# A change to a kernel

A Trainium2 kernel in raw Bass. Each change is traced through the code before it is run; then its result is given, and at the end why.

## The inputs

From the reference program:

~~~python
kernel_name = 'mk_adaln_d1_jaxref_r8_e18a4b'
~~~

The reference program's inputs, by name, type and shape:

~~~text
L0_attn_x: float32 [2, 1024, 256]
L0_attn_Wq: float32 [256, 256]
L0_attn_Wk: float32 [256, 256]
L0_attn_Wv: float32 [256, 256]
L0_attn_Wg1: float32 [256, 16]
L0_attn_Wg2: float32 [16, 256]
L0_attn_bg2: float32 [256]
L0_attn_Wgate: float32 [256, 256]
L0_attn_norm_w: float32 [16]
L0_attn_Wo: float32 [256, 256]
L0_ffn_gate_w: float32 [8, 256]
L0_ffn_expert_fc1: float32 [8, 176, 256]
L0_ffn_expert_fc2: float32 [8, 176, 256]
L0_ffn_expert_proj: float32 [8, 256, 176]
L0_ffn_shared_fc1: float32 [704, 256]
L0_ffn_shared_fc2: float32 [704, 256]
L0_ffn_shared_proj: float32 [256, 704]
L0_ffn_shared_gate_w: float32 [1, 256]
L0_c: float32 [2, 256]
L0_wmod: float32 [256, 1536]
~~~

## The kernel

This version passes the check below. Parts that the changes do not touch are left out, as marked.

~~~python
from contextlib import ExitStack
import concourse.bass as bass
from concourse import mybir
F32 = mybir.dt.float32
U32 = mybir.dt.uint32
I32 = mybir.dt.int32
ALU = mybir.AluOpType
ACT = mybir.ActivationFunctionType
AX_X = mybir.AxisListType.X
P = 128
BATCH, SEQ, HID = 2, 1024, 256
HEADS, HEAD = 16, 16
CHUNK = 64
# ... lines 14 to 16 left out
NE, TOPK, FE, FS = 8, 2, 176, 704
TOK = BATCH * SEQ
KC = HID // P
NTILE = TOK // P
BLK = 512
NBLK = TOK // BLK
BPB = SEQ // BLK
TPB = BLK // P
CPB = BLK // CHUNK
NPAIR = P // 32
FEH = FE // 2
FTS = (FS + P - 1) // P
ETILES = 40
EGRP = 8
XPAIRS = EGRP // 2
XS_ROWS = ETILES * P
HX = HID + 5
NOWHERE = 1 << 20
X_TOK, X_W0, X_TURN, X_DW, X_EXP = range(HID, HX)
# ... lines 36 to 90 stand in the diff
EARLY_UP = 3
SHARED_PARTS += [("U", NBLK - 1, f) for f in range(EARLY_UP)]
FILL_PLACES = [(4, "gates", 1), (4, "half", 1), (4, "second", 1), (4, "norm", 4), (4, "stats", 2), (4, "ln", 3),
               (4, "transposed", 2), (4, "top2", 1), (4, "scatter", len(SHARED_PARTS))]
FILL = {}
for slot_, place_, n_ in FILL_PLACES:
# ... lines 97 to 103 stand in the diff
              router, e_up, e_down, s_up, s_down, out):
    with ExitStack() as ctx:
        def sb(name, shape, dt=F32):
            return ctx.enter_context(nc.sbuf_tensor(name, shape, dt))
        def ps(name, shape):
            return ctx.enter_context(nc.psum_tensor(name, shape, F32))
        def sem(name):
            return ctx.enter_context(nc.semaphore(name))
        xs_dram = nc.dram_tensor("xs_sorted", (XS_ROWS, HX), F32, kind="Internal").ap()
        ys_dram = nc.dram_tensor("ys_tokens", (TOPK * TOK, HID), F32, kind="Internal").ap()
        work = [ps("work0", [P, 512]), ps("work1", [P, 512])]
        at_ps = [ps(f"at_ps{j}", [P, 512]) for j in range(NPAIR)]
        o_ps = [ps("o_even", [P, 512]), ps("o_odd", [P, 512])]
        x_sb = sb("x_sb", [P, NTILE, HID])
# ... lines 118 to 121 left out
        hT = sb("hT", [P, KC, BLK])
        tT = sb("tT", [P, BLK])
        lr_bias = sb("lr_bias", [P, 1])
        za = sb("za", [P, KC, BLK])
        h2T_of = [h2T[:, 0, :, :], h2T[:, 1, :, :], za[:, :, :], hT[:, :, :]]
        ktok = xn2[:, :, :].rearrange("p t (g c) -> p t g c", g=KC)
        gk = sb("gk", [P, KC, BLK])
# ... lines 129 to 133 left out
        def part(n):
            taken[0] += n
            assert taken[0] <= 12288
            return arena[:, taken[0] - n:taken[0]]
# ... lines 138 to 140 left out
        vpad = part(TPB * KC * NPAIR * 64).rearrange("p (t r w) -> p t r w", t=TPB, r=KC * NPAIR)
# ... lines 142 to 165 left out
        tmp = sb("tmp", [P, 2, HID])
        rows = sb("rows", [P, BATCH, 4, HID])
        GA, SB_, CB1, GB = range(4)
# ... lines 169 to 179 left out
        wq_sb, wk_sb, wv_sb, wgate_sb, wo_sb = (sb(n, [P, KC, HID]) for n in
                                                ("wq_sb", "wk_sb", "wv_sb", "wgate_sb", "wo_sb"))
        wg1_sb = sb("wg1_sb", [P, KC, 32])
        wg2_sb = sb("wg2_sb", [P, HID])
# ... lines 184 to 226 left out
        second = sb("second", [P, XPAIRS, 2])
        turned = sb("turned", [P, XPAIRS, 2, 2])
        goal = sb("goal", [P, XPAIRS, 2, 2])
        goal_u = sb("goal_u", [P, ETILES], U32)
        yout = er_pos[:, :, :].rearrange("p a (t c) -> p a t c", t=2)
        ld_x = [sem(f"ld_x{i}") for i in range(NBLK)]
        ld_c, ld_mod, ld_wg, ld_wgate, ld_wv, ld_wk, ld_wq, ld_wo, ld_rout, ld_sh, ld_ex = (
# ... lines 234 to 240 stand in the diff
            sem(n) for n in ("csil_ready", "csilb_ready", "modc_ready", "modr_ready", "rows_ready"))
        ln_var, ln_rstd = [sem("ln1_var"), sem("ln2_var")], [sem("ln1_rstd"), sem("ln2_rstd")]
        xn_ready, ht_ready, tt_ready = sem("xn_ready"), sem("ht_ready"), sem("tt_ready")
        zabs_done, zmin_done, zln_done = sem("zabs_done"), sem("zmin_done"), sem("zln_done")
        r_ready, gbase_ready = sem("r_ready"), sem("gbase_ready")
        neg_ready, pos_ready, fac_ready = sem("neg_ready"), sem("pos_ready"), sem("fac_ready")
        sg_ready, v_ready, kh_ready, qeo_ready, qf_ready = (
            sem(n) for n in ("sg_ready", "v_ready", "kh_ready", "qeo_ready", "qf_ready"))
        ktok_ready, kvin_ready, state_ready, decay_ready, tst_ready = (
            sem(n) for n in ("ktok_ready", "kvin_ready", "state_ready", "decay_ready", "tst_ready"))
        at_full, atm_ready, set_used = (sem(n) for n in ("at_full", "atm_ready", "set_used"))
        ms_full = sem("ms_full")
        sq_ready, mln_done, rms_ready, m_ready, y_ready = (
            sem(n) for n in ("sq_ready", "mln_done", "rms_ready", "m_ready", "y_ready"))
        woev_done, x1_ready, h2tok_ready, h2T_ready = (
            sem(n) for n in ("woev_done", "x1_ready", "h2tok_ready", "h2T_ready"))
        logit_ready, sge_ready, sgate_ready = sem("logit_ready"), sem("sge_ready"), sem("sgate_ready")
        silu_done, hs_ready, shev_done = sem("silu_done"), sem("hs_ready"), sem("shev_done")
        picked_ready, rank_full, rank_read, dlog_ready, pexp_ready, posu_ready, texp_ready = (
            sem(n) for n in ("picked_ready", "rank_full", "rank_read", "dlog_ready", "pexp_ready", "posu_ready",
                             "texp_ready"))
        xs_ready, ld_xt, xt_full, xT_ready, up_full, esilu_done, h_ready = (
            sem("xs_ready"), [sem(f"ld_xt{i}") for i in range(XPAIRS)], sem("xt_full"), sem("xT_ready"),
            sem("up_full"), sem("esilu_done"), sem("h_ready"))
        hTp_full, hTe_ready, down_full, y_out, ys_stored = (
            sem("hTp_full"), sem("hTe_ready"), sem("down_full"), sem("y_out"), [sem(f"ys_st{i}") for i in range(4)])
        goal_ready, texp1_ready, tok_ready = sem("goal_ready"), sem("texp1_ready"), sem("tok_ready")
        ld_y = [sem(f"ld_y{i}") for i in range(NBLK)]
        comb_done, out_stored = sem("comb_done"), [sem(f"out_stored{i}") for i in range(TPB)]
        def released(key):
            kind, blk, j = key
            return {
# ... lines 273 to 285 stand in the diff
                "SB": [(hs_ready, FTS * blk + j + 1)],
# ... lines 287 to 293 stand in the diff
            def __init__(self, eng, s):
                self.eng, self.s, self.n = eng, s, 0
            def did(self, ins):
                self.n += 1
                ins.then_inc(self.s, 1)
                return self.n
            def sync(self):
                self.eng.wait_ge(self.s, self.n)
        block = ctx.enter_context(nc.Block())
        @block.sync
        def _(sp):
            sp.dma_start(x_sb[:, 0:TPB, :], x[0:BLK, :].rearrange("(t p) c -> p t c", p=P)).then_inc(ld_x[0], 16)
# ... lines 306 to 310 left out
            sp.wait_ge(zero_ready, 3)
            sp.dma_start(wg1_sb[:, :, 0:LOWR], wg1.rearrange("(k p) n -> p k n", p=P)).then_inc(ld_wg, 16)
            for j in range(NPAIR):
                sp.dma_start(wg2_sb[32 * j:32 * j + LOWR, :], wg2).then_inc(ld_wg, 16)
# ... lines 315 to 328 left out
            for k in range(KC):
                up_rows = s_up[k * P:(k + 1) * P, :].rearrange("p (a f) -> p a f", a=2)
                sp.dma_start(sup_sb[:, k, :, :], up_rows[:, :, 0:(FTS - 1) * P]).then_inc(ld_sh, 16)
                sp.dma_start(sup_tail[:, k, :].rearrange("p (a f) -> p a f", a=2),
                             up_rows[:, :, (FTS - 1) * P:FS]).then_inc(ld_sh, 16)
            sp.dma_start(sdn_sb[:, 0:FTS - 1, :],
                         s_down[0:(FTS - 1) * P, :].rearrange("(f p) n -> p f n", p=P)).then_inc(ld_sh, 16)
            sp.dma_start(sdn_sb[0:FS - (FTS - 1) * P, FTS - 1, :], s_down[(FTS - 1) * P:FS, :]).then_inc(ld_sh, 16)
            sp.wait_ge(zero_ready, 5)
# ... lines 338 to 363 left out
            for t in range(NTILE):
                sp.wait_ge(comb_done, t + 1)
                sp.dma_start(out[t * P:(t + 1) * P, :], x_sb[:, t, :]).then_inc(out_stored[t % TPB], 16)
# ... lines 367 to 369 left out
        def _(pool):
            g = nc.gpsimd
            steps = Steps(pool, pool_step)
            g.memset(wg1_sb[:, :, :], 0.0).then_inc(zero_ready, 1)
            g.memset(wg2_sb[:, :], 0.0).then_inc(zero_ready, 1)
            steps.did(g.memset(lr_bias[:, :], 0.0))
            g.memset(eps_c[:, :], EPS).then_inc(zero_ready, 1)
            steps.did(g.memset(ident[:, :], 0.0))
            steps.sync()
            g.affine_select(out=ident[:, :], in_=ident[:, :], compare_op=ALU.not_equal, fill=1.0,
                            base=0, pattern=[[-1, P]], channel_multiplier=1).then_inc(ident_ready, 1)
# ... lines 381 to 393 left out
            for e in range(2):
                half = causal[CHUNK * e:CHUNK * (e + 1), :, :]
# ... lines 396 to 415 left out
            g.tensor_scalar(qsel[:, :], pmask[:, :].rearrange("p (h v) -> p h v", v=HEAD)[:, :, 0], SCALE, None,
                            ALU.mult).then_inc(const_pool, 1)
            g.memset(vpad, 0.0).then_inc(zero_ready, 1)
            g.memset(atm, 0.0).then_inc(zero_ready, 1)
# ... lines 420 to 423 left out
            for s in range(NBLK + 1):
                if s >= 1:
                    b = s - 1
                    for e in range(2):
# ... lines 428 to 431 left out
                        g.tensor_tensor(m, m, tokens_of_chunks(sg[:, b % 2, :, :], e), ALU.mult).then_inc(m_ready, 1)
                if s < NBLK:
                    for gr in range(KC):
                        pool.wait_ge(qeo_ready, 4 * s + 2 * gr + 2)
                        g.tensor_tensor(qf[:, gr, :].rearrange("p (c l) -> p c l", c=CPB), qeo[:, gr, :, 0, :],
                                        qeo[:, gr, :, 1, :], ALU.add).then_inc(qf_ready, 1)
# ... lines 438 to 442 left out
                    for gr in range(KC):
                        g.tensor_copy(decay[:, gr, :, 1:CPB],
                                      f_all[:, gr, 1:CPB].unsqueeze(1).broadcast_to([P, 32, CPB - 1])).then_inc(decay_ready, 1)
# ... lines 446 to 469 left out
            def goals(q):
# ... lines 471 to 481 left out
                g.tensor_tensor(goal[:, slot, :, :], turned[:, slot, :, :], xt[:, slot, :, X_TOK:X_W0 + 1],
                                ALU.add).then_inc(goal_ready, 2)
# ... lines 484 to 499 left out
        def silu_up(act, a, blk, f):
            m = SH_F[f][1]
            if blk >= 1 and f == 0:
                wait_unit(act, ("SD", blk - 1, 1))
            wait_unit(act, ("SA", blk, f))
            a.activation(hs[0:m, f, :], bank(("SA", blk, f))[0:m, :], ACT.Silu).then_inc(silu_done, 1)
        @block.scalar
        def _(act):
# ... lines 508 to 516 left out
            act.wait_ge(zero_ready, 3)
            def rstd_of(which, n, at):
                act.wait_ge(ln_var[which], n)
                steps.did(a.activation(lnv[:, which, :], mv[:, which, :, 1], ACT.Ln, bias=eps_c[:, 0:1]))
                steps.sync()
                a.activation(rstd[:, which, :], lnv[:, which, :], ACT.Exp, scale=-0.5).then_inc(ln_rstd[which], 1)
            rstd_of(0, 1, 0)
# ... lines 524 to 530 stand in the diff
                        silu_up(act, a, blk, f)
            def evac_h2T(b):
                for k in range(KC):
                    wait_unit(act, ("HT", b, k))
                    a.activation(h2T_of[b][:, k, :], bank(("HT", b, k))[:, :], ACT.Copy).then_inc(h2T_ready, 1)
# ... lines 536 to 539 left out
            def evac_v(s, jj):
                wait_unit(act, ("V", s, jj))
                for t in range(2):
                    ins = a.activation(free_dims(vpad[:, 2 * jj + t, 0, 0:1], [[64, KC * NPAIR], [48, 2], [1, HEAD]]),
                                       bank(("V", s, jj))[:, t * HID:(t + 1) * HID]
                                       .rearrange("p (r h v) -> p r h v", h=2, v=HEAD), ACT.Copy)
                ins.then_inc(v_ready, 1)
            def evac_xT(s):
                row = s // BPB
                for k in range(KC):
                    wait_unit(act, ("XT", s, k))
                    a.activation(hT[:, k, :], bank(("XT", s, k))[:, :], ACT.Identity,
                                 bias=cols[:, 0, k, row:row + 1], scale=cols[:, 1, k, row:row + 1]).then_inc(ht_ready, 1)
            def x_rows(s):
                act.wait_ge(nmr_ready, s)
                for t in range(TPB):
                    ins = a.activation(xn[:, t, :], x_sb[:, s * TPB + t, :], ACT.Identity,
                                       bias=nmr[:, 0, t:t + 1], scale=rstd[:, 0, t:t + 1])
                ins.then_inc(xn_ready, 1)
            def evac_low_rank(s):
                wait_unit(act, ("LR", s, 0))
                if s == 0:
                    act.wait_ge(const_pool, 1)
                a.activation(tT[:, :], bank(("LR", s, 0))[:, :], ACT.Identity,
# ... lines 564 to 571 stand in the diff
                steps.sync()
                a.activation(za[:, :, :], za[:, :, :], ACT.Ln, bias=1.0).then_inc(zln_done, 1)
            def gate_exps(s):
                for gr in range(KC):
                    act.wait_ge(r_ready, 2 * s + gr + 1)
                    if s >= 1 and gr == 0:
                        act.wait_ge(qeo_ready, 4 * s)
                    a.activation(er_neg[:, gr, :], gk[:, gr, :], ACT.Exp, scale=-1.0 / GATE_NORM).then_inc(neg_ready, 1)
                for gr in range(KC):
                    a.activation(er_pos[:, gr, :], gk[:, gr, :], ACT.Exp, scale=1.0 / GATE_NORM).then_inc(pos_ready, 1)
# ... lines 582 to 587 left out
            def out_squares(b):
                act.wait_ge(set_used, 2 * b + 2)
                for e in range(2):
                    if b >= 1:
                        act.wait_ge(y_ready, 2 * b)
                    a.activation(sq[:, e, :], o_ps[e][:, :], ACT.Square).then_inc(sq_ready, 1)
            def out_rms(b):
                for e in range(2):
                    act.wait_ge(ms_full, 2 * b + e + 1)
                    a.activation(sq[:, e, :], at_ps[e][:, :], ACT.Ln, bias=eps_c[:, 0:1]).then_inc(mln_done, 1)
                for e in range(2):
                    act.wait_ge(mln_done, 2 * b + e + 1)
# ... lines 600 to 606 left out
            for s in range(NBLK + 1):
# ... lines 608 to 613 left out
                if s < NBLK:
                    if s >= 2:
                        act.wait_ge(m_ready, 2 * (s - 1))
                    for gr in range(KC):
                        wait_unit(act, ("G", s, gr))
                        a.activation(sg[:, s % 2, gr, :], bank(("G", s, gr))[:, :], ACT.Silu).then_inc(sg_ready, 1)
# ... lines 620 to 623 left out
                if s < NBLK:
                    if b >= 0:
                        act.wait_ge(set_used, 2 * b + 1)
                    else:
                        act.wait_ge(zero_ready, 4)
# ... lines 629 to 651 left out
                if s < NBLK:
                    evac_v(s, 1)
                    for gr in range(KC):
                        wait_unit(act, ("KT", s, gr))
                        a.activation(ktok[:, :, gr, :], bank(("KT", s, gr))[:, :].rearrange("p (t c) -> p t c", t=TPB),
                                     ACT.Copy).then_inc(ktok_ready, 1)
# ... lines 658 to 677 left out
            a.activation(dtop[:, :, :], dtop[:, :, :], ACT.Copy).then_inc(pexp_ready, 1)
# ... lines 679 to 681 left out
            def evac_rows(i, u):
                act.wait_ge(xt_full, i + 1)
                a.activation(xT[:, u % 2, :], at_ps[u % 2][:, 0:KC * P], ACT.Copy).then_inc(xT_ready, 1)
            def expert_silu(i, u):
                act.wait_ge(up_full, i + 1)
                a.activation(esil[:, u % 2, :], at_ps[2 + u % 2][:, 0:FE], ACT.Silu).then_inc(esilu_done, 1)
# ... lines 688 to 723 left out
        def routing_b(dve, v, steps):
# ... lines 725 to 752 left out
            v.tensor_tensor(posf[:, :, :], at_ps[2][:, 0:P].rearrange("p (t e) -> p t e", t=NTILE),
                            base[:, :, :].rearrange("p e t -> p t e"), ALU.add).then_inc(rank_read, 1)
# ... lines 755 to 762 left out
        def _(dve):
# ... lines 764 to 788 left out
            v.tensor_copy(csil_b[:, :, :, :], csil[:, :, :].unsqueeze(3).broadcast_to([P, KC, BATCH, P])).then_inc(csilb_ready, 1)
            ln_rows(0, 1, xn, 0, xn_ready)
            steps.sync()
            wait_unit(dve, ("MODC", 0, 0))
            modc = bank(("MODC", 0, 0))[:, 0:4 * BATCH].rearrange("p (w k b) -> p w k b", w=2, k=KC)
            v.tensor_copy(cols[:, 0, :, :], modc[:, 0, :, :]).then_inc(modc_ready, 1)
            v.tensor_scalar(cols[:, 1, :, :], modc[:, 1, :, :], 1.0, None, ALU.add).then_inc(modc_ready, 1)
            def finish_mod_rows(b):
                dve.wait_ge(modr_ready, 2 * b + 2)
# ... lines 798 to 816 left out
            def mult_up(blk, f):
                m = SH_F[f][1]
                dve.wait_ge(silu_done, FTS * blk + f + 1)
                if f < FTS - 1:
                    wait_unit(dve, ("SB", blk, f))
# ... lines 822 to 824 left out
                v.tensor_tensor(hs[0:m, f, :], linear, hs[0:m, f, :], ALU.mult).then_inc(hs_ready, 1)
            def add_down(blk, jj, into=None):
                wait_unit(dve, ("SD", blk, jj))
# ... lines 828 to 837 left out
                dve.wait_ge(shev_done, 2 * blk + jj + 1)
                steps.sync()
                xv = x_sb[:, blk * TPB + 2 * jj:blk * TPB + 2 * jj + 2, :]
                if into is None:
                    steps.did(v.tensor_tensor(xv, xv, tmp[:, :, :], ALU.add))
                else:
                    v.tensor_tensor(into, xv, tmp[:, :, :], ALU.add).then_inc(comb_done, 2)
            def fill(s, place):
                for kind, blk, i in FILL.get((s, place), ()):
                    (mult_up if kind == "U" else add_down)(blk, i)
            def evac_logits(b):
                tl = slice(b * TPB, (b + 1) * TPB)
                wait_unit(dve, ("RT", b, 0))
                v.tensor_copy(logits[:, tl, :], bank(("RT", b, 0))[:, 0:TPB * NROUT].rearrange("p (t e) -> p t e", t=TPB)
                              ).then_inc(logit_ready, 1)
# ... lines 853 to 859 left out
            def sgate_of(b):
                tl = slice(b * TPB, (b + 1) * TPB)
                dve.wait_ge(sge_ready, b + 1)
                steps.did(v.tensor_scalar(sgate[:, tl], sgate_e[:, tl], 1.0, None, ALU.add))
                steps.sync()
                steps.did(v.reciprocal(sgate[:, tl], sgate[:, tl]))
                steps.sync()
            def z_min(s):
                if s >= 1:
# ... lines 869 to 877 stand in the diff
                steps.did(v.tensor_tensor(gk[:, gr, :], gk[:, gr, :], za[:, gr, :], ALU.subtract))
                steps.sync()
                starts = gk[:, gr, :].rearrange("p (c l) -> p c l", c=CPB)[:, :, 0]
                v.tensor_copy(gbase[:, gr, :], starts).then_inc(gbase_ready, 1)
# ... lines 882 to 884 left out
                v.tensor_tensor_scan(gk[:, gr, :], resets[:, :], gk[:, gr, :], 0.0,
                                     ALU.mult, ALU.add).then_inc(r_ready, 1)
            def mask_scores(n):
                if n >= 2:
                    dve.wait_ge(set_used, n - 1)
                for j in range(NPAIR):
                    dve.wait_ge(at_full, NPAIR * n + j + 1)
                    v.copy_predicated(atm[:, n % 2, j, :], causal[:, :, :].bitcast(U32).rearrange("p r l -> p (r l)"),
                                      at_ps[j][:, :]).then_inc(atm_ready, 1)
            def h2_rows(b):
                ln_rows(1, b + 1, xn2, b * TPB, None)
                steps.sync()
                ht = h2tok[:, b * TPB:(b + 1) * TPB, 0:HID]
                bc = [rows[:, b // BPB, w, :].unsqueeze(1).broadcast_to([P, TPB, HID]) for w in (CB1, SB_)]
                steps.did(v.tensor_tensor(xn2[:, :, :], xn2[:, :, :], bc[0], ALU.mult))
                steps.sync()
                v.tensor_tensor(ht, xn2[:, :, :], bc[1], ALU.add).then_inc(h2tok_ready, 1)
            def gated_out(b):
                for e in range(2):
                    dve.wait_ge(m_ready, 2 * b + e + 1)
                    ov = o_ps[e][:, :].rearrange("p (g t l) -> p g t l", g=KC, t=TPB)
# ... lines 906 to 921 stand in the diff
                if s >= 1:
# ... lines 923 to 931 stand in the diff
                if s % BPB:
                    steps.did(v.tensor_tensor(carry[:, :, :], state[:, 1 - s % 2, :, :, CPB - 1],
                                              f_all[:, :, 0:1].broadcast_to([P, KC, 32]), ALU.mult))
                    steps.sync()
                    steps.did(v.tensor_tensor(kv_in[:, :, :, 0], kv_in[:, :, :, 0], carry[:, :, :], ALU.add))
                    steps.sync()
                if s >= 1:
                    dve.wait_ge(tst_ready, s)
                v.tensor_tensor_scan(state[:, s % 2, :, :, :].rearrange("p g v c -> p (g v c)"),
                                     decay[:, :, :, :].rearrange("p g v c -> p (g v c)"),
                                     kv_in[:, :, :, :].rearrange("p g v c -> p (g v c)"), 0.0,
                                     ALU.mult, ALU.add).then_inc(state_ready, 1)
            dve.wait_ge(const_pool, 1)
            z_min(0)
            for s in range(NBLK + 1):
# ... lines 947 to 949 left out
                if b >= 0:
                    if s == 1:
                        dve.wait_ge(xs_zero, 16 * (ETILES // 4))
                        dve.wait_ge(zero_ready, 5)
# ... lines 954 to 971 left out
                if s < NBLK:
                    for gr in range(KC):
                        wait_unit(dve, ("K", s, gr))
                        dve.wait_ge(neg_ready, 2 * s + gr + 1)
                        v.tensor_tensor(kh[:, gr, :], bank(("K", s, gr))[:, :], er_neg[:, gr, :], ALU.mult).then_inc(kh_ready, 1)
# ... lines 977 to 982 left out
                if s + 1 < NBLK:
                    dve.wait_ge(ln_rstd[0], s + 2)
                    v.scalar_tensor_tensor(out=nmr[:, 0, :], in0=mv[:, 0, :, 0], scalar=-1.0, in1=rstd[:, 0, :],
                                           op0=ALU.mult, op1=ALU.mult).then_inc(nmr_ready, 1)
                if s < NBLK:
                    for gr in range(KC):
                        wait_unit(dve, ("Q", s, gr))
                        dve.wait_ge(pos_ready, 2 * s + gr + 1)
                        for h_ in range(2):
                            v.scalar_tensor_tensor(
                                out=qeo[:, gr, :, h_, :], in0=bank(("Q", s, gr))[:, :].rearrange("p (c l) -> p c l", c=CPB),
                                scalar=qsel[:, h_:h_ + 1], in1=er_pos[:, gr, :].rearrange("p (c l) -> p c l", c=CPB),
# ... lines 995 to 1008 stand in the diff
            fill(NBLK, "ln")
            fill(NBLK, "transposed")
            evac_logits(NBLK - 1)
            top_two(NBLK - 1)
# ... lines 1013 to 1017 left out
            def expert_h(i, u):
                dve.wait_ge(esilu_done, i + 1)
                v.tensor_tensor(esil[:, u % 2, :], at_ps[2 + u % 2][:, FE:2 * FE], esil[:, u % 2, :],
                                ALU.mult).then_inc(h_ready, 1)
            def evac_hT(i, u):
                dve.wait_ge(hTp_full, i + 1)
                v.tensor_copy(hTe[0:FEH, u % 2, :], o_ps[u % 2][0:FEH, 0:2 * P]).then_inc(hTe_ready, 1)
            def evac_y(i, u):
                dve.wait_ge(down_full, i + 1)
                dve.wait_ge(goal_ready, i + 2 - u % 2)
                v.tensor_scalar(yout[:, (u // 2) % 2, u % 2, :], work[u % 2][:, 0:HID],
                                goal[:, (u // 2) % XPAIRS, u % 2, 1:2], None, ALU.mult).then_inc(y_out, 1)
# ... lines 1030 to 1051 left out
            def combine(n):
# ... lines 1053 to 1061 left out
                xv = x_sb[:, t:t + 2, :]
                if t >= NTILE - TPB:
                    steps.did(v.tensor_tensor(xv, y0, xv, ALU.add))
                else:
                    v.tensor_tensor(xv, y0, xv, ALU.add).then_inc(comb_done, 2)
# ... lines 1067 to 1077 left out
        def shared_up(pe, t_, begin, blk, f):
# ... lines 1079 to 1081 left out
            if f == FTS - 1:
# ... lines 1083 to 1086 left out
                ins.then_inc(unit_full, 1)
                return
            for kind, w in (("SA", 0), ("SB", 1)):
# ... lines 1090 to 1093 left out
                ins.then_inc(unit_full, 1)
        def shared_down(pe, t_, begin, blk, jj):
            pe.wait_ge(hs_ready, FTS * (blk + 1))
            o = begin(("SD", blk, jj))
            for t in range(2):
                tk = slice((2 * jj + t) * P, (2 * jj + t + 1) * P)
                for f, (_, m) in enumerate(SH_F):
                    ins = t_.matmul(o[:, t * HID:(t + 1) * HID], hs[0:m, f, tk], sdn_sb[0:m, f, :],
                                    start=(f == 0), stop=(f == FTS - 1))
            ins.then_inc(unit_full, 1)
        @block.tensor
# ... lines 1105 to 1120 stand in the diff
            o = begin(("MODC", 0, 0))
            for w in range(2):
                for h in range(KC):
                    for k in range(KC):
                        c0 = w * HID + h * P
                        ins = t_.matmul(o[:, (w * KC + h) * BATCH:(w * KC + h + 1) * BATCH], wmod_sb[:, k, c0:c0 + P],
                                        csil[:, k, :], start=(k == 0), stop=(k == KC - 1))
            ins.then_inc(unit_full, 1)
# ... lines 1129 to 1137 stand in the diff
                ins.then_inc(modr_full, 1)
            pe.wait_ge(ident_ready, 1)
            def score(n, q, j):
                tl, gr = q // KC, q % KC
                r = slice(32 * j, 32 * j + 32)
                for e in range(2):
                    c = 4 * (n % 2) + 2 * tl + e
                    ins = t_.matmul(at_ps[j][CHUNK * e:CHUNK * (e + 1), q * P:(q + 1) * P],
                                    kh[r, gr, c * CHUNK:(c + 1) * CHUNK],
# ... lines 1147 to 1158 stand in the diff
            def scores_second(b):
                for j in range(NPAIR):
                    pe.wait_ge(atm_ready, NPAIR * 2 * b + j + 1)
                    for q in range(2 * KC):
                        score(2 * b + 1, q, j)
            def o_reg(gr, t):
                return slice((gr * TPB + t) * CHUNK, (gr * TPB + t + 1) * CHUNK)
# ... lines 1166 to 1178 left out
            def from_chunk(b, n):
                pe.wait_ge(atm_ready, NPAIR * (n + 1))
                for tl in range(2):
                    t = 2 * (n % 2) + tl
                    for gr in range(KC):
                        for h in range(2):
                            q = (tl * KC + gr) * P + h * CHUNK
                            for e in range(2):
                                ks = slice(CHUNK * e, CHUNK * (e + 1))
# ... lines 1188 to 1193 left out
            def fill(s, place):
                for kind, blk, i in FILL.get((s, place), ()):
                    (shared_up if kind == "U" else shared_down)(pe, t_, begin, blk, i)
            def transpose_h2(b):
                pe.wait_ge(h2tok_ready, b + 1)
                for k in range(KC):
# ... lines 1200 to 1202 left out
                    ins.then_inc(unit_full, 1)
            def router(b):
# ... lines 1205 to 1210 left out
                ins.then_inc(unit_full, 1)
            def values(s, jj):
# ... lines 1213 to 1218 left out
                ins.then_inc(unit_full, 1)
            def transpose_x(s):
                pe.wait_ge(xn_ready, s + 1)
                for k in range(KC):
                    o = begin(("XT", s, k))
                    for t in range(TPB):
                        ins = t_.transpose(o[:, t * P:(t + 1) * P], xn[:, t, k * P:(k + 1) * P], ident[:, :])
                    ins.then_inc(unit_full, 1)
            def low_rank(s):
                pe.wait_ge(ht_ready, 2 * s + 2)
                o = begin(("LR", s, 0))
                for gr in range(KC):
                    for k in range(KC):
                        r = slice(32 * (2 * gr + k), 32 * (2 * gr + k) + 32)
                        ins = t_.matmul(o[r, :], wg1_sb[:, k, :], hT[:, k, :], start=True, stop=True)
# ... lines 1234 to 1248 stand in the diff
                    t_.matmul(at_ps[e][:, :], bd16[:, :], sq[:, e, :], start=True, stop=True).then_inc(ms_full, 1)
            def key_rows(s):
                for gr in range(KC):
                    o = begin(("KT", s, gr))
                    pe.wait_ge(kh_ready, 2 * s + gr + 1)
                    for t in range(TPB):
                        ins = t_.transpose(o[:, t * P:(t + 1) * P], kh[:, gr, t * P:(t + 1) * P], ident[:, :])
                    ins.then_inc(unit_full, 1)
            def project_out(b, jj):
                if b == 0:
                    pe.wait_ge(rows_ready, 1)
                pe.wait_ge(y_ready, 2 * b + 2)
                o = begin(("WO", b, jj))
                for t in range(2):
                    tk = slice((2 * jj + t) * P, (2 * jj + t + 1) * P)
                    for k in range(KC):
# ... lines 1265 to 1285 stand in the diff
            low_rank(0)
            mod_rows(0, 1)
            gate_logits(0)
# ... lines 1289 to 1314 stand in the diff
                if s < NBLK:
                    if s == 0:
                        pe.wait_ge(ld_wv, 16)
# ... lines 1318 to 1323 stand in the diff
                fill(s, "half")
                if b >= 0:
# ... lines 1326 to 1335 stand in the diff
                if s < NBLK:
                    if s == 0:
                        pe.wait_ge(ld_wq, 16)
                    for gr in range(KC):
                        project(("Q", s, gr), wq_sb, gr, hT)
                    values(s, 1)
                    key_rows(s)
                if s + 1 < NBLK:
                    transpose_x(s + 1)
                if b >= 0:
# ... lines 1346 to 1361 stand in the diff
            fill(NBLK, "transposed")
            router(NBLK - 1)
            fill(NBLK, "top2")
            pe.wait_ge(picked_ready, 1)
            pv = picked[:, :, :].rearrange("p t e -> p (t e)")
            t_.matmul(at_ps[2][:, 0:P], tri[:, :], pv, start=True, stop=True)
            t_.matmul(at_ps[2][:, P:2 * P], ones[:, :], pv, start=True, stop=True).then_inc(rank_full, 1)
# ... lines 1369 to 1430 left out
            pe.wait_ge(mln_done, 2 * NBLK)
# ... lines 1432 to 1474 left out
~~~

## The check

Each version is built for the chip and then run in the instruction-level simulator with its race detector on. The run must end, and the outputs must be finite and agree with the reference within bounds. A version can fail by a data race, a semaphore race, a deadlock, NaN or inf, wrong values, a read of memory that it has not written, or a refusal by the build. The simulator fills memory that was never written with NaN and refuses most reads of bytes that still belong to an earlier tile.

## Change 1, to the kernel above

~~~diff
--- before.py
+++ after.py
@@ -36,55 +36,64 @@
 NROUT = NE + 1
 SCALE = HEAD ** -0.5
 SH_F = [(f * P, min(P, FS - f * P)) for f in range(FTS)]
+BANKS = {("G", 0): 0, ("G", 1): 1, ("V", 0): 0, ("HT", 0): 1, ("HT", 1): 0, ("K", 0): 1, ("RT", 0): 0, ("K", 1): 2,
+         ("Q", 0): 3, ("Q", 1): 1, ("V", 1): 0, ("KT", 0): 2, ("KT", 1): 3, ("XT", 0): 1, ("XT", 1): 0, ("WO", 0): 2,
+         ("LR", 0): 3, ("WO", 1): 1, ("Z", 0): 2, ("Z", 1): 3}
 def unit_order():
-    units = [("MODC", 0, 0)]
-    def both(kind, blk):
-        units.extend([(kind, blk, 0), (kind, blk, 1)])
+    units = [(("MODC", 0, 0), 0)]
+    def put(kind, blk, j):
+        units.append(((kind, blk, j), BANKS[kind, j]))
+    def turn(*keys):
+        for key in keys:
+            units.append((key, 1 - units[-1][1] % 2))
+    def part(kind, blk, i):
+        turn(*([("SD", blk, i)] if kind == "D" else [("SA", blk, i)] + [("SB", blk, i)][:i < FTS - 1]))
     def fill(s, place):
-        for part, blk, i in FILL.get((s, place), ()):
-            units.extend([("SD", blk, i)] if part == "D" else [("SA", blk, i)] + [("SB", blk, i)][:i < FTS - 1])
-    both("XT", 0)
-    units.append(("LR", 0, 0))
-    for s in range(NBLK + 1):
+        for kind, blk, i in FILL.get((s, place), ()):
+            part(kind, blk, i)
+    for kind, j in (("XT", 0), ("XT", 1), ("LR", 0), ("Z", 0), ("Z", 1)):
+        put(kind, 0, j)
+    for s in range(NBLK):
         b, h = s - 1, s - 2
-        if s < NBLK:
-            both("G", s)
-        fill(s, "gates")
-        if s < NBLK:
-            units.append(("V", s, 0))
+        put("G", s, 0)
+        put("G", s, 1)
+        put("V", s, 0)
         if h >= 0:
-            both("HT", h)
+            put("HT", h, 0)
+            put("HT", h, 1)
+        put("K", s, 0)
         if h >= 0:
-            units.append(("RT", h, 0))
-        fill(s, "half")
-        fill(s, "second")
-        if s < NBLK:
-            both("K", s)
-        fill(s, "norm")
-        if s < NBLK:
-            both("Q", s)
-            units.append(("V", s, 1))
-            both("KT", s)
+            put("RT", h, 0)
+        for kind, j in (("K", 1), ("Q", 0), ("Q", 1), ("V", 1), ("KT", 0), ("KT", 1)):
+            put(kind, s, j)
         if s + 1 < NBLK:
-            both("XT", s + 1)
+            put("XT", s + 1, 0)
+            put("XT", s + 1, 1)
         if b >= 0:
-            units.append(("WO", b, 0))
+            put("WO", b, 0)
         if s + 1 < NBLK:
-            units.append(("LR", s + 1, 0))
+            put("LR", s + 1, 0)
         if b >= 0:
-            units.append(("WO", b, 1))
-        if s < NBLK:
-            both("KV", s)
+            put("WO", b, 1)
+        if s + 1 < NBLK:
+            put("Z", s + 1, 0)
+            put("Z", s + 1, 1)
+    fill(NBLK, "gates")
+    turn(("HT", NBLK - 2, 0), ("HT", NBLK - 2, 1), ("RT", NBLK - 2, 0))
+    fill(NBLK, "half")
+    fill(NBLK, "second")
+    fill(NBLK, "norm")
+    turn(("WO", NBLK - 1, 0), ("WO", NBLK - 1, 1))
     fill(NBLK, "stats")
     fill(NBLK, "ln")
-    both("HT", NBLK - 1)
+    turn(("HT", NBLK - 1, 0), ("HT", NBLK - 1, 1))
     fill(NBLK, "transposed")
-    units.append(("RT", NBLK - 1, 0))
+    turn(("RT", NBLK - 1, 0))
     fill(NBLK, "top2")
     fill(NBLK, "scatter")
     for f in range(EARLY_UP, FTS):
-        units.extend([("SA", NBLK - 1, f)] + [("SB", NBLK - 1, f)][:f < FTS - 1])
-    both("SD", NBLK - 1)
+        part("U", NBLK - 1, f)
+    turn(("SD", NBLK - 1, 0), ("SD", NBLK - 1, 1))
     return units
 SHARED_PARTS = [(kind, blk, i) for blk in range(NBLK - 1)
                 for kind, n in (("U", FTS), ("D", 2)) for i in range(n)]
@@ -97,7 +106,9 @@
     FILL[slot_, place_] = SHARED_PARTS[:n_]
     del SHARED_PARTS[:n_]
 UNITS = unit_order()
-TURN = {key: n for n, key in enumerate(UNITS)}
+TURN = {key: n for n, (key, _) in enumerate(UNITS)}
+BANK_OF = dict(UNITS)
+LAST_IN_BANK = {key: next((k for k, w in reversed(UNITS[:n]) if w == at), None) for n, (key, at) in enumerate(UNITS)}
 def free_dims(ap, dims):
     return bass.AP(ap.tensor, ap.offset, [list(ap.ap[0])] + [list(d) for d in dims])
 def adaln_moe(nc, x, cT, wmod, wq, wk, wv, wg1, wg2, bg2, wgate, norm_w, wo,
@@ -234,7 +245,7 @@
             sem(n) for n in ("ld_c", "ld_mod", "ld_wg", "ld_wgate", "ld_wv", "ld_wk", "ld_wq",
                              "ld_wo", "ld_rout", "ld_sh", "ld_ex"))
         xs_zero = sem("xs_zero")
-        const_pool, ident_ready, zero_ready, z_full = sem("const_pool"), sem("ident_ready"), sem("zero_ready"), sem("z_full")
+        const_pool, ident_ready, zero_ready, kv_full = sem("const_pool"), sem("ident_ready"), sem("zero_ready"), sem("kv_full")
         unit_full, modr_full, nmr_ready, ld_modr = sem("unit_full"), sem("modr_full"), sem("nmr_ready"), sem("ld_modr")
         dve_step, act_step, pool_step = sem("dve_step"), sem("act_step"), sem("pool_step")
         csil_ready, csilb_ready, modc_ready, modr_ready, rows_ready = (
@@ -273,13 +284,13 @@
                 "MODC": [(modc_ready, 2)],
                 "XT": [(ht_ready, 2 * blk + j + 1)],
                 "LR": [(tt_ready, blk + 1)],
+                "Z": [(zabs_done, 2 * blk + j + 1), (zmin_done, 2 * blk + j + 1)],
                 "G": [(sg_ready, 2 * blk + j + 1)],
                 "V": [(v_ready, 2 * blk + j + 1)],
                 "K": [(kh_ready, 2 * blk + j + 1)],
                 "WO": [(woev_done, 2 * blk + j + 1)],
                 "Q": [(qeo_ready, 4 * blk + 2 * j + 2)],
                 "KT": [(ktok_ready, 2 * blk + j + 1)],
-                "KV": [(kvin_ready, 2 * blk + j + 1)],
                 "HT": [(h2T_ready, 2 * blk + j + 1)],
                 "RT": [(logit_ready, blk + 1)],
                 "SA": [(silu_done, FTS * blk + j + 1)] if j < FTS - 1 else [(hs_ready, FTS * blk + j + 1)],
@@ -287,7 +298,7 @@
                 "SD": [(shev_done, 2 * blk + j + 1)],
             }[kind]
         def bank(key):
-            return work[TURN[key] % 2]
+            return (work + at_ps[2:])[BANK_OF[key]]
         def wait_unit(eng, key):
             eng.wait_ge(unit_full, TURN[key] + 1)
         class Steps:
@@ -524,7 +535,7 @@
             def evac_mod_rows(b, h):
                 act.wait_ge(modr_full, 2 * b + h + 1)
                 a.activation(rows[:, b, 2 * h:2 * h + 2, :].rearrange("p a n -> p (a n)"),
-                             at_ps[h][:, :], ACT.Copy).then_inc(modr_ready, 1)
+                             (o_ps if b else at_ps)[h][:, :], ACT.Copy).then_inc(modr_ready, 1)
             def fill(s, place):
                 for kind, blk, f in FILL.get((s, place), ()):
                     if kind == "U":
@@ -564,8 +575,8 @@
                              bias=lr_bias[:, 0:1]).then_inc(tt_ready, 1)
             def z_abs(s):
                 for gr in range(KC):
-                    act.wait_ge(z_full, 2 * s + gr + 1)
-                    a.activation(za[:, gr, :], at_ps[2 + gr][:, :], ACT.Abs).then_inc(zabs_done, 1)
+                    wait_unit(act, ("Z", s, gr))
+                    a.activation(za[:, gr, :], bank(("Z", s, gr))[:, :], ACT.Abs).then_inc(zabs_done, 1)
             def softplus(s):
                 act.wait_ge(zabs_done, 2 * s + 2)
                 steps.did(a.activation(za[:, :, :], za[:, :, :], ACT.Exp, scale=-1.0))
@@ -869,9 +880,9 @@
                     dve.wait_ge(pos_ready, 2 * s)
                     dve.wait_ge(fac_ready, 2 * s)
                 for gr in range(KC):
-                    dve.wait_ge(z_full, 2 * s + gr + 1)
+                    wait_unit(dve, ("Z", s, gr))
                     dve.wait_ge(zabs_done, 2 * s + gr + 1)
-                    v.tensor_scalar(gk[:, gr, :], at_ps[2 + gr][:, :], 0.0, None, ALU.min).then_inc(zmin_done, 1)
+                    v.tensor_scalar(gk[:, gr, :], bank(("Z", s, gr))[:, :], 0.0, None, ALU.min).then_inc(zmin_done, 1)
             def log_gate(s, gr):
                 dve.wait_ge(zln_done, s + 1)
                 dve.wait_ge(zmin_done, 2 * s + gr + 1)
@@ -906,16 +917,15 @@
                     yv = yT[:, :, :].rearrange("p g (t h l) -> p g t h l", t=TPB, h=2)[:, :, :, e, :]
                     v.tensor_tensor(yv, ov, sq[:, e, :].rearrange("p (g t l) -> p g t l", g=KC, t=TPB),
                                     ALU.mult).then_inc(y_ready, 1)
-            def add_out(b):
-                for jj in range(2):
-                    wait_unit(dve, ("WO", b, jj))
-                    steps.sync()
-                    ga2 = rows[:, b // BPB, GA, :].unsqueeze(1).broadcast_to([P, 2, HID])
-                    v.tensor_tensor(tmp[:, :, :], bank(("WO", b, jj))[:, :].rearrange("p (t c) -> p t c", t=2), ga2,
-                                    ALU.mult).then_inc(woev_done, 1)
-                    dve.wait_ge(woev_done, 2 * b + jj + 1)
-                    xv = x_sb[:, b * TPB + 2 * jj:b * TPB + 2 * jj + 2, :]
-                    steps.did(v.tensor_tensor(xv, xv, tmp[:, :, :], ALU.add))
+            def add_out(b, jj):
+                wait_unit(dve, ("WO", b, jj))
+                steps.sync()
+                ga2 = rows[:, b // BPB, GA, :].unsqueeze(1).broadcast_to([P, 2, HID])
+                v.tensor_tensor(tmp[:, :, :], bank(("WO", b, jj))[:, :].rearrange("p (t c) -> p t c", t=2), ga2,
+                                ALU.mult).then_inc(woev_done, 1)
+                dve.wait_ge(woev_done, 2 * b + jj + 1)
+                xv = x_sb[:, b * TPB + 2 * jj:b * TPB + 2 * jj + 2, :]
+                steps.did(v.tensor_tensor(xv, xv, tmp[:, :, :], ALU.add))
                 steps.sync()
             def next_state(s):
                 dve.wait_ge(fac_ready, 2 * s + 2)
@@ -923,9 +933,9 @@
                     steps.sync()
                 kv_v = kv_in[:, :, :, :].rearrange("p g v (t h) -> p g t h v", h=2)
                 for e in range(2):
-                    wait_unit(dve, ("KV", s, e))
+                    dve.wait_ge(kv_full, 2 * s + e + 1)
                     fl = f_last[:, :, :].rearrange("p g (t h) -> p g t h", h=2)[:, :, :, e]
-                    v.tensor_tensor(kv_v[:, :, :, e, :], bank(("KV", s, e))[:, 0:256].rearrange("p (g t v) -> p g t v", g=KC, t=TPB),
+                    v.tensor_tensor(kv_v[:, :, :, e, :], at_ps[e][:, 0:256].rearrange("p (g t v) -> p g t v", g=KC, t=TPB),
                                     fl.unsqueeze(3).broadcast_to([P, KC, TPB, 32]), ALU.mult).then_inc(kvin_ready, 1)
                 dve.wait_ge(kvin_ready, 2 * s + 2)
                 dve.wait_ge(decay_ready, 2 * s + 2)
@@ -995,14 +1005,17 @@
                                 op0=ALU.mult, op1=ALU.mult).then_inc(qeo_ready, 1)
                 if b >= 0:
                     gated_out(b)
-                    add_out(b)
+                    add_out(b, 0)
                 else:
                     finish_mod_rows(0)
+                if s < NBLK:
+                    next_state(s)
+                if b >= 0:
+                    add_out(b, 1)
+                else:
                     scale_wo()
                 if s + 1 < NBLK:
                     z_min(s + 1)
-                if s < NBLK:
-                    next_state(s)
             ln_stats(1, (NBLK - 1) * TPB)
             fill(NBLK, "stats")
             h2_rows(NBLK - 1)
@@ -1105,16 +1118,17 @@
         def _(pe):
             t_ = nc.tensor
             def begin(key):
-                n = TURN[key]
-                if n >= 2:
-                    for s, val in released(UNITS[n - 2]):
+                if LAST_IN_BANK[key]:
+                    for s, val in released(LAST_IN_BANK[key]):
                         pe.wait_ge(s, val)
                 return bank(key)
-            def project(key, w, gr, rhs):
+            def project(key, w, gr, rhs, between=lambda: None):
                 o = begin(key)
                 for k in range(KC):
                     ins = t_.matmul(o[:, :], w[:, k, gr * P:(gr + 1) * P], rhs[:, k, :],
                                     start=(k == 0), stop=(k == KC - 1))
+                    if k < KC - 1:
+                        between()
                 ins.then_inc(unit_full, 1)
             pe.wait_ge(csil_ready, 1)
             pe.wait_ge(ld_mod, 16)
@@ -1129,9 +1143,7 @@
             pe.wait_ge(csilb_ready, 1)
             def mod_rows(b, h):
                 pe.wait_ge(ld_modr, 16)
-                if b >= 1:
-                    pe.wait_ge(modr_ready, 2 * (b - 1) + h + 1)
-                o = at_ps[h]
+                o = (o_ps if b else at_ps)[h]
                 for k in range(KC):
                     ins = t_.matmul(o[:, :], csil_b[:, k, b, :], wmod_sb[:, k, (h + 1) * 512:(h + 2) * 512],
                                     start=(k == 0), stop=(k == KC - 1))
@@ -1147,12 +1159,14 @@
                                     qeo[r, gr, c, :, :].rearrange("p h l -> p (h l)"), start=True, stop=True)
                 if q == 2 * KC - 1:
                     ins.then_inc(at_full, 1)
-            def scores_first(b):
-                for q in range(2 * KC):
+            def scores_first(b, first_q, last_q):
+                for q in range(first_q, last_q):
                     for j in range(NPAIR):
+                        if q == 0 and j == 0:
+                            pe.wait_ge(kvin_ready, 2 * b + 2)
                         if q == 0 and j == KC:
-                            pe.wait_ge(zabs_done, 2 * b + 2)
-                            pe.wait_ge(zmin_done, 2 * b + 2)
+                            pe.wait_ge(zabs_done, 2 * min(b + 2, NBLK))
+                            pe.wait_ge(zmin_done, 2 * min(b + 2, NBLK))
                         if b >= 1 and q == 0:
                             pe.wait_ge(atm_ready, NPAIR * (2 * b - 1) + j + 1)
                         score(2 * b, q, j)
@@ -1234,15 +1248,11 @@
                 ins.then_inc(unit_full, 1)
             def gate_logits(s):
                 pe.wait_ge(tt_ready, s + 1)
-                if s == 1:
-                    pe.wait_ge(zabs_done, 2)
-                    pe.wait_ge(zmin_done, 2)
-                elif s >= 2:
-                    pe.wait_ge(atm_ready, 2 * NPAIR * (s - 1))
+                o = [begin(("Z", s, gr)) for gr in range(KC)]
                 for gr in range(KC):
                     r = slice(64 * gr, 64 * gr + 64)
-                    t_.matmul(at_ps[2 + gr][:, :], wg2_sb[r, gr * P:(gr + 1) * P], tT[r, :], start=True, stop=True
-                              ).then_inc(z_full, 1)
+                    t_.matmul(o[gr][:, :], wg2_sb[r, gr * P:(gr + 1) * P], tT[r, :], start=True, stop=True
+                              ).then_inc(unit_full, 1)
             def mean_squares(b):
                 for e in range(2):
                     pe.wait_ge(sq_ready, 2 * b + e + 1)
@@ -1265,21 +1275,24 @@
                         ins = t_.matmul(o[:, t * HID:(t + 1) * HID], yT[:, k, tk], wo_sb[:, k, :],
                                         start=(k == 0), stop=(k == KC - 1))
                 ins.then_inc(unit_full, 1)
-            def key_values(s):
-                pe.wait_ge(ktok_ready, 2 * s + 2)
-                pe.wait_ge(v_ready, 2 * s + 2)
-                for e in range(2):
-                    o = begin(("KV", s, e))
-                    ks = slice(CHUNK * e, CHUNK * (e + 1))
-                    for gr in range(KC):
-                        for t in range(TPB):
-                            reg = slice((gr * TPB + t) * 32, (gr * TPB + t + 1) * 32)
-                            for j in range(NPAIR):
-                                r = slice(32 * j, 32 * j + 32)
-                                ins = t_.matmul(o[r, reg], ktok[ks, t, gr, r],
-                                                free_dims(vpad[ks, t, gr * NPAIR + j, 0:1], [[48, 2], [1, HEAD]]),
-                                                start=True, stop=True)
-                    ins.then_inc(unit_full, 1)
+            def key_values(s, e):
+                if e == 0:
+                    pe.wait_ge(ktok_ready, 2 * s + 2)
+                    pe.wait_ge(v_ready, 2 * s + 2)
+                    if s == 0:
+                        pe.wait_ge(modr_ready, 2)
+                    else:
+                        pe.wait_ge(mln_done, 2 * s)
+                ks = slice(CHUNK * e, CHUNK * (e + 1))
+                for gr in range(KC):
+                    for t in range(TPB):
+                        reg = slice((gr * TPB + t) * 32, (gr * TPB + t + 1) * 32)
+                        for j in range(NPAIR):
+                            r = slice(32 * j, 32 * j + 32)
+                            ins = t_.matmul(at_ps[e][r, reg], ktok[ks, t, gr, r],
+                                            free_dims(vpad[ks, t, gr * NPAIR + j, 0:1], [[48, 2], [1, HEAD]]),
+                                            start=True, stop=True)
+                ins.then_inc(kv_full, 1)
             transpose_x(0)
             mod_rows(0, 0)
             pe.wait_ge(ld_wg, 16 * (NPAIR + 3))
@@ -1289,26 +1302,28 @@
             pe.wait_ge(const_pool, 1)
             for s in range(NBLK + 1):
                 b, h = s - 1, s - 2
+                if b >= 0:
+                    pe.wait_ge(kh_ready, 2 * b + 2)
+                    pe.wait_ge(qeo_ready, 4 * b + 4)
                 if s < NBLK:
                     if s == 0:
                         pe.wait_ge(ld_wgate, 16)
                     project(("G", s, 0), wgate_sb, 0, hT)
-                if b >= 0:
-                    pe.wait_ge(kh_ready, 2 * b + 2)
-                    pe.wait_ge(qeo_ready, 4 * b + 4)
-                    if b >= 1:
-                        pe.wait_ge(mln_done, 2 * b)
+                    if b >= 0:
+                        scores_first(b, 0, KC)
+                        project(("G", s, 1), wgate_sb, 1, hT, between=lambda: scores_first(b, KC, 2 * KC))
                     else:
-                        pe.wait_ge(modr_ready, 2 * BATCH)
-                    scores_first(b)
-                if s < NBLK:
-                    project(("G", s, 1), wgate_sb, 1, hT)
+                        project(("G", s, 1), wgate_sb, 1, hT)
+                else:
+                    scores_first(b, 0, 2 * KC)
                 fill(s, "gates")
                 if b >= 0:
                     pe.wait_ge(qf_ready, 2 * b + 2)
                     pe.wait_ge(tst_ready, b + 1)
                     if b >= 1:
                         pe.wait_ge(y_ready, 2 * b)
+                    else:
+                        pe.wait_ge(modr_ready, 2 * BATCH)
                     from_state(b)
                     scores_second(b)
                     from_chunk(b, 2 * b)
@@ -1318,6 +1333,11 @@
                     values(s, 0)
                 if h >= 0:
                     transpose_h2(h)
+                if s < NBLK:
+                    if s == 0:
+                        pe.wait_ge(ld_wk, 16)
+                    project(("K", s, 0), wk_sb, 0, hT)
+                if h >= 0:
                     if h == 0:
                         pe.wait_ge(ld_rout, 16)
                     router(h)
@@ -1326,10 +1346,7 @@
                     from_chunk(b, 2 * b + 1)
                 fill(s, "second")
                 if s < NBLK:
-                    if s == 0:
-                        pe.wait_ge(ld_wk, 16)
-                    for gr in range(KC):
-                        project(("K", s, gr), wk_sb, gr, hT)
+                    project(("K", s, 1), wk_sb, 1, hT)
                 if b >= 0:
                     mean_squares(b)
                 fill(s, "norm")
@@ -1346,16 +1363,18 @@
                     project_out(b, 0)
                 else:
                     mod_rows(1, 0)
+                if s < NBLK:
+                    key_values(s, 0)
                 if s + 1 < NBLK:
                     low_rank(s + 1)
+                if s < NBLK:
+                    key_values(s, 1)
                 if b >= 0:
                     project_out(b, 1)
                 else:
                     mod_rows(1, 1)
                 if s + 1 < NBLK:
                     gate_logits(s + 1)
-                if s < NBLK:
-                    key_values(s)
             fill(NBLK, "stats")
             fill(NBLK, "ln")
             transpose_h2(NBLK - 1)
~~~

### Trace

1. Hunks in order.
- `BANKS`, `unit_order`, `TURN`, `BANK_OF`, `LAST_IN_BANK`: units get explicit banks 0..3, with 2 and 3 being `at_ps[2]`, `at_ps[3]`.
- `z_full` becomes `kv_full`. `released` gains "Z" and loses "KV". `bank` indexes `work + at_ps[2:]`.
- `evac_mod_rows`, `mod_rows`: batch 1 goes through `o_ps`, and the `modr_ready` wait goes.
- `z_abs`, `z_min`, `gate_logits`: Z becomes a unit.
- `add_out` is split by jj. `next_state` reads `at_ps[e]` and sits between the halves, before `z_min`.
- `begin`, `project(between)`, `scores_first(b, first_q, last_q)` with new waits.
- `key_values(s, e)` writes `at_ps[e]`. The PE main loop moves K0 before the router, splits the scores round G1, and moves both key_values.

2. Does the unit list match the PE's order? For s < 4 the list is G0 G1 V0 HT0 HT1 K0 RT K1 Q0 Q1 V1 KT0 KT1 XT0 XT1 WO0 LR WO1 Z0 Z1. The PE issues G0, G1, `values(s, 0)`, `transpose_h2(h)`, K0, `router(h)`, K1, Q0, Q1, `values(s, 1)`, `key_rows`, `transpose_x`, `project_out(b, 0)`, `low_rank`, `project_out(b, 1)`, `gate_logits`. Every FILL place is slot 4, so dropping fill for s < 4 loses nothing. In slot 4: gates, HT(2), RT(2), half, second, norm, WO(3), stats, ln, HT(3). Same on both sides, so each `TURN[key] + 1` is the right `unit_full` count.

3. Bank reuse among units, middle slot s=2. G0 (0) follows XT(2,1); G1 (1) follows WO(0,1); V0 (0) follows G0; HT0 (1) G1; HT1 (0) V0; K0 (1) HT0; RT (0) HT1; K1 (2) Z(2,0); Q0 (3) Z(2,1); Q1 (1) K0; V1 (0) RT; KT0 (2) K1; KT1 (3) Q0; XT0 (1) Q1; XT1 (0) V1; WO0 (2) KT0; LR (3) KT1; WO1 (1) XT0; Z0 (2) WO0; Z1 (3) LR. Each `begin` waits on `released(LAST_IN_BANK[key])`. First trip: XT(0,0) in bank 1 has no predecessor, XT(0,1) follows MODC, and Z(0,1) follows LR(0). Z's release lists both readers, `zabs_done` and `zmin_done`.

4. The non-unit writers of banks 2 and 3 are the scores. Is Z(b+1) drained before scores(b)? `zabs_done, 2 * min(b + 2, NBLK)` stands before j=2; for b=0 it is 4, covering Z(1,*). These are produced in the slot before, so it is reachable. For b=3 the value is 8, already met, and the last unit in bank 2 is then WO(2,0), in bank 3 KT(3,1). KT(3,1) is covered by `ktok_ready, 2 * s + 2` in `key_values(3, 0)`. WO(2,0) has no direct wait. The DVE runs `add_out(2, 0)`, which itself waits `woev_done` 5, and only then `next_state(3)`, whose `kvin_ready` reaches 8. `scores_first` waits `kvin_ready, 2 * b + 2` = 8 at j=0. That closes WO(2,0) by a completed chain.

5. The other way: may K1 overwrite scores the DVE still reads? K1 follows `from_chunk(b, 2b+1)`, which waits `atm_ready, NPAIR * (n + 1)` = 4(2b+2), so every mask read is over. Q0 comes later still. K0, moved ahead of that point, uses bank 1 only.

6. `at_ps[0]` and `[1]`: `key_values(0, 0)` waits `modr_ready` 2, meaning mod_rows(0,*) evacuated. For s>=1 it waits `mln_done, 2 * s`, which is both `out_rms(s-1)` reads. The removed `mln_done` wait before the scores is replaced by `kvin_ready`, which orders them after key_values, itself after mln. `mean_squares` follows all masks. Both e halves are drained by 2b+2 before j=0.

7. `o_ps` for `mod_rows(1, *)`: first use in slot 0. `from_state(0)` waits `modr_ready, 2 * BATCH` = 4. No race there. The two evacuations read the same `(o_ps if b else at_ps)[h]`.

8. Interleaving inside G(s,1): start at k=0, scores q=2,3, then stop at k=1. The PSUM page clears bits only in the bank of the starting matmul; scores go to `at_ps`, G1 to `work1`. The accumulation survives. The lambda is called at once, so b is current. `at_full` still fires once per j at q=3.

9. Row tiles sharing a PSUM bank. `key_values` e uses rows 64e and writes only `at_ps[e]`, one row tile per bank; output slices r are column tiles. Z gr uses rows 64gr into banks 2 and 3 separately. The score j into `at_ps[j]` follows `kvin_ready` for j=0,1 and the Z waits for j=2,3. None of these has two row tiles in flight in one bank.

10. Data moved earlier. K(s,0) evacuation writes `kh[:, 0, :]`; its readers `scores_first(b)`, `scores_second(b)` and `key_rows(b)` precede K0 on the PE, whose matmuls complete in order, and the DVE waits for K0's `unit_full`. `from_chunk` as printed works from atm; its elided operand lines are not seen. hT holds XT(s) until XT(s+1), issued after all its readers.

11. Deadlock. PE in slot s: WO0 needs y_ready; key_values(s,0) needs ktok, v and mln, all before y or produced by ACT ahead of XT; LR needs ht; key_values(s,1); WO1; then Z0 needs woev 2b+1. DVE: `add_out(b, 0)` gives that, `next_state(s)` needs `kv_full` 2s+2, issued before WO1, then `add_out(b, 1)`. No PE step up to Z waits on add_out(b,1). The next G1 needs woev 2b+2, and DVE reaches it without PE help. K0 before RT adds only HT0's release, and the old RT needed h2T as well. V1 needs RT's `logit_ready`; the evacuation line's place in the DVE loop is left out. The old order made K1 need it sooner, so it must come early. Slot 0: key_values(0,0) now waits `modr_ready` 2 before LR(1); ACT's placement of evac_mod_rows(0,1) is left out. `fac_ready`'s placement on ACT is also unseen.

12. `tmp` in the split add_out: the first half ends with `steps.did`, and the closing `steps.sync()` stays in the function, so the second half's tmp write comes after the add. `scale_wo` moves after next_state(0); project_out(0) still waits `rows_ready`. `next_state` before `z_min(s+1)` touches kv_in, f_last, f_all, decay, carry, state and `at_ps[e]`, none written by z_min.

13. Build matters. DVE and ACT read PSUM operands as before, and eight PSUM tensors stay eight. Other uses of `UNITS` in left-out lines are unseen.

14. Nothing printed fails. The riskiest access is scores(3) into `at_ps[2]` after WO(2,0), closed by `pe.wait_ge(kvin_ready, 2 * b + 2)` with next_state placed behind add_out(b, 0). The remaining doubt is a cycle through left-out ACT lines. The forecast is a pass.

Verdict before the run: it passes the check (chance of passing: 88 in 100).

### Result

The version passed the check. It also gave the right result on a Trainium2 chip.

## Why change 1 passed

A near version failed with a data race:

~~~text
PsumBankConflict: PSUM bank conflict (core 0): Activation READ(at_ps2) and the earlier DVE READ(at_ps2) both use PSUM bank 4, partitions 0-31, and nothing orders them: the earlier instruction is DVE instruction #17 and engine Activation is only synchronized with DVE instructions through #16.
Prior Instruction I-1332 : DVE TensorScalarPtr wait:S[unit_full]>=5 out=[dt.float32@gk_set:[[1024, 128], [1, 512]]] in=[dt.float32@at_ps2_set:[[512, 128], [1, 512]], 0] op0=AluOpType.min reverse0=False op1=AluOpType.bypass reverse1=False apply_transpose=False is_tensor_scalar_addr=False is_scalar_tensor_tensor=False is_tensor_tensor_scan=False negate_second_output=False  update:S[zmin_done]++1
[cut]
~~~

From that version to this one:

~~~diff
--- before.py
+++ after.py
@@ -882,4 +882,5 @@
                 for gr in range(KC):
                     wait_unit(dve, ("Z", s, gr))
+                    dve.wait_ge(zabs_done, 2 * s + gr + 1)
                     v.tensor_scalar(gk[:, gr, :], bank(("Z", s, gr))[:, :], 0.0, None, ALU.min).then_inc(zmin_done, 1)
             def log_gate(s, gr):
~~~

ScalarE and VectorE both read each Z bank. `z_abs` runs `a.activation(za[:, gr, :], bank(("Z", s, gr))[:, :], ACT.Abs)` and `z_min` runs the `ALU.min` on the same bank, each after `wait_unit` on the same unit. That wait orders them after the matmul, not against each other. `dve.wait_ge(zabs_done, 2 * s + gr + 1)` does the latter: the increment sits on the Abs itself, so the min starts once that read is complete.

The near version differs only by lacking this line. Its I-1332 waits for `unit_full` >= 5 and nothing else. Counting MODC, XT, XT, LR, Z gives Z(0, 0), bank entry 2, `at_ps2`. The message names an Activation READ of `at_ps2` that nothing orders with that DVE READ; it is likely the Abs of `z_abs(0)`, since the second instruction is cut.

The rule comes from the message and the PSUM page: two engines on one bank and quadrant collide, reads against reads included. That page measured the error on trn2; the near version on a chip is not run. The line also stood in the earlier passing kernel, where it protected `at_ps[2 + gr]`.

The trace in hindsight. The forecast was right, but no step tests the two Z readers against each other. Step 3 uses `zabs_done` and `zmin_done` only as release counts for the PE, so the wait that the near version lacks was never weighed. Steps 3 to 6 do close bank reuse; their counts (woev 5, kvin 8, zabs 4 and 8) recount correctly. Step 4's "The non-unit writers of banks 2 and 3 are the scores" is false as a general statement: the printed rank matmuls also write `at_ps[2]` outside the unit list, and `expert_silu` and `expert_h` read later non-unit results from `at_ps[2 + u % 2]`. The rank matmuls come after `from_chunk(3, 7)`, whose `atm_ready` wait covers the last mask reads, so the slip does no harm there.

Step 11, "DVE reaches it without PE help", is false: `add_out(b, 1)` waits for WO1's `unit_full`, and `next_state(s)` for `kv_full` 2s+2, both PE increments, though already issued.

Step 11 rests on left-out ACT and DVE lines ("must come early" is a guess), steps 10 and 13 on left-out operands and uses. The pass settles the deadlock doubt, and the chip run gave right results.

To carry over. When a PSUM result read by both ScalarE and VectorE is given new banks or a new full semaphore, check that one reader waits for the other's completion, besides both waiting for the matmul.
